# Scalar-engine scheduling of the mid-stream normalisation around the hand-over from the cross-attention turns to the feed-forward steps

A Trainium2 kernel in raw Bass, reviewed for correctness before it was run.

## The reference

~~~python
import numpy as np
import jax
import jax.numpy as jnp
def _softmax(x, axis=-1):
    return jax.nn.softmax(x, axis=axis)
def _gelu(x):
    return jax.nn.gelu(x, approximate=True)
def _silu(x):
    return jax.nn.silu(x)
def _sigmoid(x):
    return jax.nn.sigmoid(x)
def _layernorm(x, axis=-1, eps=1e-05):
    m = jnp.mean(x, axis=axis, keepdims=True)
    v = jnp.var(x, axis=axis, keepdims=True)
    return (x - m) / jnp.sqrt(v + eps)
def _scatter_add(tgt, idx, src, axis=0):
    return tgt.at[idx].add(src)
def _segment_sum(src, seg, n):
    return jax.ops.segment_sum(src, seg, n)
kernel_name = 'mk_flamingo_gated_d1_seqx_r4_0e9701'
def setup_inputs(seed: int=0):
    np.random.seed(seed)
    _w = jnp.asarray
    def _rec_inputs():
        import jax
        import jax.numpy as jnp
        _rk = jax.random.key(seed)
        x = -0.0003929 + 0.9999 * jax.random.normal(jax.random.fold_in(_rk, 1), (8, 256, 256), jnp.float32)
        _lenS = 256 - jax.random.randint(jax.random.fold_in(_rk, 7), (8,), 0, max(1, 256 // 4) + 1, jnp.int32)
        _lenS2 = 256 - jax.random.randint(jax.random.fold_in(_rk, 8), (8,), 0, max(1, 256 // 4) + 1, jnp.int32)
        _ctx_1024P = jax.random.normal(jax.random.fold_in(_rk, 11), (8, 16, 256), jnp.float32)
        _ctx_1024c = jax.random.dirichlet(jax.random.fold_in(_rk, 511), 0.3 * jnp.ones((16,), jnp.float32), (8, 256))
        _ctx_1024t = jnp.einsum('bsk,bkd->bsd', _ctx_1024c, _ctx_1024P)
        _ctx_1024t = _ctx_1024t * jax.lax.rsqrt(jnp.mean(jnp.square(_ctx_1024t)) + 1e-12) * 0.953939
        ctx_1024 = 2.81802e-05 + 1.00001 * (_ctx_1024t + 0.3 * jax.random.normal(jax.random.fold_in(_rk, 611), (8, 256, 256), jnp.float32))
        _validS = jnp.arange(256)[None, :] < _lenS[:, None]
        _validS2 = jnp.arange(256)[None, :] < _lenS2[:, None]
        _causal = jnp.tril(jnp.ones((256, 256), dtype=bool))
        mask_BxSxS2_ik1 = jnp.where(jnp.broadcast_to(_validS2[:, None, :], (8, 256, 256)), 1, 0).astype(jnp.int32)
        _g = jax.random.normal(jax.random.fold_in(_rk, 9001), (2, 1), jnp.float32)
        _g = jnp.sign(_g) * jnp.maximum(jnp.abs(_g), 1.0) + (_g == 0) * 1.0
        g_xattn = _g[0]
        g_ffn = _g[1]
        return (x, ctx_1024, mask_BxSxS2_ik1, g_xattn, g_ffn)
    x, ctx_1024, mask_BxSxS2_ik1, g_xattn, g_ffn = _rec_inputs()
    def _L0_xattn_setup():
        import jax, jax.numpy as jnp
        import numpy as np
        B, L, H = (8, 512, 256)
        SCALE = float(np.sqrt(H))
        EPS = 1e-05
        key = jax.random.key(seed)
        ks = jax.random.split(key, 12)
        s = 1.0 / np.sqrt(H)
        return {'queries': jax.random.normal(ks[0], (B, L, H), jnp.float32), 'keys': jax.random.normal(ks[1], (B, L, H), jnp.float32), 'values': jax.random.normal(ks[2], (B, L, H), jnp.float32), 'mask': jax.random.randint(ks[3], (B, L, L), 0, 2, jnp.int32), 'Wq': jax.random.normal(ks[4], (H, H), jnp.float32) * s, 'bq': jnp.zeros((H,), jnp.float32), 'Wk': jax.random.normal(ks[5], (H, H), jnp.float32) * s, 'bk': jnp.zeros((H,), jnp.float32), 'Wv': jax.random.normal(ks[6], (H, H), jnp.float32) * s, 'bv': jnp.zeros((H,), jnp.float32), 'ln_gamma': jnp.ones((H,), jnp.float32), 'ln_beta': jnp.zeros((H,), jnp.float32)}
    _L0_xattn_all = _L0_xattn_setup()
    _L0_xattn_in = {k: v for k, v in _L0_xattn_all.items() if k in ('Wq', 'bq', 'Wk', 'bk', 'Wv', 'bv', 'ln_gamma', 'ln_beta')}
    del _L0_xattn_all
    def _L0_ffn_setup():
        import jax, jax.numpy as jnp
        import numpy as np
        DIM = 256
        DEPTH = 2
        HEADS = 8
        DIM_HEAD = 64
        WINDOW = 128
        INNER = HEADS * DIM_HEAD
        HID = int(DIM * 4 * 2 / 3)
        B, N = (2, 2048)
        QK_SCALE = 8.0
        def shift_token(t):
            t1, t2 = jnp.split(t, 2, axis=-1)
            t2 = jnp.pad(t2, ((0, 0), (1, 0), (0, 0)))[:, :-1]
            return jnp.concatenate([t1, t2], axis=-1)
        def l2norm(t):
            return t / jnp.clip(jnp.linalg.norm(t, axis=-1, keepdims=True), 1e-12)
        def rotate_half(x):
            x1, x2 = jnp.split(x, 2, axis=-1)
            return jnp.concatenate([-x2, x1], axis=-1)
        def rotary_xpos(q, k):
            n = q.shape[-2]
            half_idx = jnp.arange(0, DIM_HEAD, 2, dtype=jnp.float32)
            inv_freq = 1.0 / 10000.0 ** (half_idx / DIM_HEAD)
            t = jnp.arange(n, dtype=jnp.float32)
            freqs = t[:, None] * inv_freq[None, :]
            freqs = jnp.concatenate([freqs, freqs], axis=-1)
            base = (half_idx + 0.4 * DIM_HEAD) / (1.4 * DIM_HEAD)
            power = (t - n // 2) / float(WINDOW // 2)
            scale = base[None, :] ** power[:, None]
            scale = jnp.concatenate([scale, scale], axis=-1)
            cos, sin = (jnp.cos(freqs), jnp.sin(freqs))
            q = q * cos * scale + rotate_half(q) * sin * scale
            k = k * cos / scale + rotate_half(k) * sin / scale
            return (q, k)
        def local_attention(q, k, v):
            b, h, n, d = q.shape
            w = n // WINDOW
            bq = q.reshape(b, h, w, WINDOW, d) * QK_SCALE
            bk = k.reshape(b, h, w, WINDOW, d)
            bv = v.reshape(b, h, w, WINDOW, d)
            def look_around(t):
                p = jnp.pad(t, ((0, 0), (0, 0), (1, 0), (0, 0), (0, 0)))
                return jnp.concatenate([p[:, :, :w], p[:, :, 1:]], axis=3)
            bk, bv = (look_around(bk), look_around(bv))
            bt = jnp.arange(n).reshape(w, WINDOW)
            btp = jnp.pad(bt, ((1, 0), (0, 0)), constant_values=-1)
            btk = jnp.concatenate([btp[:w], btp[1:]], axis=1)
            sim = jnp.einsum('bhwid,bhwjd->bhwij', bq, bk)
            i = bt[:, :, None]
            j = btk[:, None, :]
            mask = (i < j) | (i > j + WINDOW) | (j == -1)
            sim = jnp.where(mask, -jnp.finfo(sim.dtype).max, sim)
            attn = jax.nn.softmax(sim, axis=-1)
            out = jnp.einsum('bhwij,bhwjd->bhwid', attn, bv)
            return out.reshape(b, h, n, d)
        def _layer(x, wqkv, qs, ksc, wo, lg, lb, w1, b1, w2, b2):
            b, n, _ = x.shape
            h = shift_token(x)
            qkv = h @ wqkv
            q, k, v = jnp.split(qkv, 3, axis=-1)
            to_heads = lambda t: t.reshape(b, n, HEADS, DIM_HEAD).transpose(0, 2, 1, 3)
            q, k, v = (to_heads(q), to_heads(k), to_heads(v))
            q = l2norm(q) * qs
            k = l2norm(k) * ksc
            q, k = rotary_xpos(q, k)
            o = local_attention(q, k, v)
            o = o.transpose(0, 2, 1, 3).reshape(b, n, INNER)
            x = x + o @ wo
            h = shift_token(x)
            mu = h.mean(-1, keepdims=True)
            var = h.var(-1, keepdims=True)
            h = (h - mu) / jnp.sqrt(var + 1e-05) * lg + lb
            h = h @ w1 + b1
            a, g = jnp.split(h, 2, axis=-1)
            h = a * jax.nn.gelu(g, approximate=False)
            x = x + h @ w2 + b2
            return x
        key = jax.random.key(seed)
        ks = jax.random.split(key, 6)
        return {'x': jax.random.normal(ks[0], (B, N, DIM), jnp.float32), 'wqkv': jax.random.normal(ks[1], (DEPTH, DIM, 3 * INNER), jnp.float32) * 0.02, 'q_scale': jnp.ones((DEPTH, DIM_HEAD), jnp.float32), 'k_scale': jnp.ones((DEPTH, DIM_HEAD), jnp.float32), 'wo': jax.random.normal(ks[2], (DEPTH, INNER, DIM), jnp.float32) * 0.02, 'ln_g': jnp.ones((DEPTH, DIM), jnp.float32), 'ln_b': jnp.zeros((DEPTH, DIM), jnp.float32), 'w1': jax.random.normal(ks[3], (DEPTH, DIM, 2 * HID), jnp.float32) * 0.02, 'b1': jnp.zeros((DEPTH, 2 * HID), jnp.float32), 'w2': jax.random.normal(ks[4], (DEPTH, HID, DIM), jnp.float32) * 0.02, 'b2': jnp.zeros((DEPTH, DIM), jnp.float32)}
    _L0_ffn_all = _L0_ffn_setup()
    _L0_ffn_in = {k: v for k, v in _L0_ffn_all.items() if k in ('wqkv', 'q_scale', 'k_scale', 'wo', 'ln_g', 'ln_b', 'w1', 'b1', 'w2', 'b2')}
    del _L0_ffn_all
    return {'x': x, 'ctx_1024': ctx_1024, 'mask_BxSxS2_ik1': mask_BxSxS2_ik1, 'g_xattn': g_xattn, 'g_ffn': g_ffn, 'L0_xattn_Wq': _L0_xattn_in['Wq'], 'L0_xattn_bq': _L0_xattn_in['bq'], 'L0_xattn_Wk': _L0_xattn_in['Wk'], 'L0_xattn_bk': _L0_xattn_in['bk'], 'L0_xattn_Wv': _L0_xattn_in['Wv'], 'L0_xattn_bv': _L0_xattn_in['bv'], 'L0_xattn_ln_gamma': _L0_xattn_in['ln_gamma'], 'L0_xattn_ln_beta': _L0_xattn_in['ln_beta'], 'L0_ffn_wqkv': _L0_ffn_in['wqkv'], 'L0_ffn_q_scale': _L0_ffn_in['q_scale'], 'L0_ffn_k_scale': _L0_ffn_in['k_scale'], 'L0_ffn_wo': _L0_ffn_in['wo'], 'L0_ffn_ln_g': _L0_ffn_in['ln_g'], 'L0_ffn_ln_b': _L0_ffn_in['ln_b'], 'L0_ffn_w1': _L0_ffn_in['w1'], 'L0_ffn_b1': _L0_ffn_in['b1'], 'L0_ffn_w2': _L0_ffn_in['w2'], 'L0_ffn_b2': _L0_ffn_in['b2']}
def reference(x, ctx_1024, mask_BxSxS2_ik1, g_xattn, g_ffn, L0_xattn_Wq, L0_xattn_bq, L0_xattn_Wk, L0_xattn_bk, L0_xattn_Wv, L0_xattn_bv, L0_xattn_ln_gamma, L0_xattn_ln_beta, L0_ffn_wqkv, L0_ffn_q_scale, L0_ffn_k_scale, L0_ffn_wo, L0_ffn_ln_g, L0_ffn_ln_b, L0_ffn_w1, L0_ffn_b1, L0_ffn_w2, L0_ffn_b2):
    import jax
    import jax.numpy as jnp
    def _L0_xattn_ref(queries, keys, values, mask, Wq, bq, Wk, bk, Wv, bv, ln_gamma, ln_beta):
        import jax, jax.numpy as jnp
        import numpy as np
        B, L, H = (8, 512, 256)
        SCALE = float(np.sqrt(H))
        EPS = 1e-05
        Q = queries @ Wq + bq
        K = keys @ Wk + bk
        V = values @ Wv + bv
        scores = jnp.einsum('bik,bjk->bij', Q, K) / SCALE
        scores = jnp.where(mask == 0, -jnp.inf, scores)
        probs = jax.nn.softmax(scores, axis=-1)
        context = jnp.einsum('bij,bjk->bik', probs, V)
        mu = jnp.mean(context, axis=-1, keepdims=True)
        var = jnp.var(context, axis=-1, keepdims=True)
        normed = (context - mu) * jax.lax.rsqrt(var + EPS)
        return normed * ln_gamma + ln_beta
    def _L0_ffn_ref(x, wqkv, q_scale, k_scale, wo, ln_g, ln_b, w1, b1, w2, b2):
        import jax, jax.numpy as jnp
        import numpy as np
        DIM = 256
        DEPTH = 2
        HEADS = 8
        DIM_HEAD = 64
        WINDOW = 128
        INNER = HEADS * DIM_HEAD
        HID = int(DIM * 4 * 2 / 3)
        B, N = (2, 2048)
        QK_SCALE = 8.0
        def shift_token(t):
            t1, t2 = jnp.split(t, 2, axis=-1)
            t2 = jnp.pad(t2, ((0, 0), (1, 0), (0, 0)))[:, :-1]
            return jnp.concatenate([t1, t2], axis=-1)
        def l2norm(t):
            return t / jnp.clip(jnp.linalg.norm(t, axis=-1, keepdims=True), 1e-12)
        def rotate_half(x):
            x1, x2 = jnp.split(x, 2, axis=-1)
            return jnp.concatenate([-x2, x1], axis=-1)
        def rotary_xpos(q, k):
            n = q.shape[-2]
            half_idx = jnp.arange(0, DIM_HEAD, 2, dtype=jnp.float32)
            inv_freq = 1.0 / 10000.0 ** (half_idx / DIM_HEAD)
            t = jnp.arange(n, dtype=jnp.float32)
            freqs = t[:, None] * inv_freq[None, :]
            freqs = jnp.concatenate([freqs, freqs], axis=-1)
            base = (half_idx + 0.4 * DIM_HEAD) / (1.4 * DIM_HEAD)
            power = (t - n // 2) / float(WINDOW // 2)
            scale = base[None, :] ** power[:, None]
            scale = jnp.concatenate([scale, scale], axis=-1)
            cos, sin = (jnp.cos(freqs), jnp.sin(freqs))
            q = q * cos * scale + rotate_half(q) * sin * scale
            k = k * cos / scale + rotate_half(k) * sin / scale
            return (q, k)
        def local_attention(q, k, v):
            b, h, n, d = q.shape
            w = n // WINDOW
            bq = q.reshape(b, h, w, WINDOW, d) * QK_SCALE
            bk = k.reshape(b, h, w, WINDOW, d)
            bv = v.reshape(b, h, w, WINDOW, d)
            def look_around(t):
                p = jnp.pad(t, ((0, 0), (0, 0), (1, 0), (0, 0), (0, 0)))
                return jnp.concatenate([p[:, :, :w], p[:, :, 1:]], axis=3)
            bk, bv = (look_around(bk), look_around(bv))
            bt = jnp.arange(n).reshape(w, WINDOW)
            btp = jnp.pad(bt, ((1, 0), (0, 0)), constant_values=-1)
            btk = jnp.concatenate([btp[:w], btp[1:]], axis=1)
            sim = jnp.einsum('bhwid,bhwjd->bhwij', bq, bk)
            i = bt[:, :, None]
            j = btk[:, None, :]
            mask = (i < j) | (i > j + WINDOW) | (j == -1)
            sim = jnp.where(mask, -jnp.finfo(sim.dtype).max, sim)
            attn = jax.nn.softmax(sim, axis=-1)
            out = jnp.einsum('bhwij,bhwjd->bhwid', attn, bv)
            return out.reshape(b, h, n, d)
        def _layer(x, wqkv, qs, ksc, wo, lg, lb, w1, b1, w2, b2):
            b, n, _ = x.shape
            h = shift_token(x)
            qkv = h @ wqkv
            q, k, v = jnp.split(qkv, 3, axis=-1)
            to_heads = lambda t: t.reshape(b, n, HEADS, DIM_HEAD).transpose(0, 2, 1, 3)
            q, k, v = (to_heads(q), to_heads(k), to_heads(v))
            q = l2norm(q) * qs
            k = l2norm(k) * ksc
            q, k = rotary_xpos(q, k)
            o = local_attention(q, k, v)
            o = o.transpose(0, 2, 1, 3).reshape(b, n, INNER)
            x = x + o @ wo
            h = shift_token(x)
            mu = h.mean(-1, keepdims=True)
            var = h.var(-1, keepdims=True)
            h = (h - mu) / jnp.sqrt(var + 1e-05) * lg + lb
            h = h @ w1 + b1
            a, g = jnp.split(h, 2, axis=-1)
            h = a * jax.nn.gelu(g, approximate=False)
            x = x + h @ w2 + b2
            return x
        for l in range(DEPTH):
            x = _layer(x, wqkv[l], q_scale[l], k_scale[l], wo[l], ln_g[l], ln_b[l], w1[l], b1[l], w2[l], b2[l])
        return x
    x = x + jnp.tanh(g_xattn[0]) * _L0_xattn_ref(_layernorm(x, axis=-1), ctx_1024, ctx_1024, mask_BxSxS2_ik1, L0_xattn_Wq, L0_xattn_bq, L0_xattn_Wk, L0_xattn_bk, L0_xattn_Wv, L0_xattn_bv, L0_xattn_ln_gamma, L0_xattn_ln_beta)
    x = x + jnp.tanh(g_ffn[0]) * _L0_ffn_ref(_layernorm(x, axis=-1), L0_ffn_wqkv, L0_ffn_q_scale, L0_ffn_k_scale, L0_ffn_wo, L0_ffn_ln_g, L0_ffn_ln_b, L0_ffn_w1, L0_ffn_b1, L0_ffn_w2, L0_ffn_b2)
    return x
_drawn_inputs = setup_inputs
def setup_inputs(seed=0):
    import zlib
    import numpy as np
    out = dict(_drawn_inputs(seed))
    spreads = {'L0_xattn_bq': (0.0, 0.34),
     'L0_xattn_bk': (0.0, 0.8),
     'L0_xattn_bv': (0.0, 0.1),
     'L0_xattn_ln_gamma': (1.0, 0.2),
     'L0_xattn_ln_beta': (0.0, 0.1),
     'L0_ffn_q_scale': (1.0, 0.6),
     'L0_ffn_k_scale': (1.0, 0.6),
     'L0_ffn_ln_g': (1.0, 0.2),
     'L0_ffn_ln_b': (0.0, 0.513),
     'L0_ffn_b1': (0.0, 0.1),
     'L0_ffn_b2': (0.0, 0.1)}
    factors = {}
    for name, (base, spread) in spreads.items():
        noise = np.random.default_rng([zlib.crc32(name.encode()), seed]).standard_normal(out[name].shape)
        drawn = base * np.exp(spread * noise) if base else spread * noise
        out[name] = jnp.asarray(drawn.astype(out[name].dtype))
    for name, factor in factors.items():
        out[name] = (out[name] * factor).astype(out[name].dtype)
    return out
~~~

## The kernel before

This version failed with a data race:

~~~text
RaceCondition: Single-core race (core 0)
WRITE(arena) without proper synchronization with prior op WRITE(arena) which is Activation instruction #110, but this WRITE is only synchronized with Activation instructions through #108.
Prior Instruction I-3025 : ACT Activation wait:S[y_stored]>=96 out=[dt.float32@arena_set+8192:[[10240, 128], [1, 256]]] in=[dt.float32@arena_set+7680:[[10240, 128], [1, 256]], dt.float32@mid_mr_set:[[2, 128], [1, 1]], dt.float32@xrs_set+4:[[6, 128], [1, 1]], 0] func=ActivationFunctionType.Identity  update:S[y_done_x]++1
Current Instruction I-3029 : ACT Activation wait:S[y_stored]>=96 out=[dt.float32@arena_set+8192:[[10240, 128], [1, 256]]] in=[dt.float32@arena_set+7680:[[10240, 128], [1, 256]], dt.float32@mid_mr_set:[[2, 128], [1, 1]], dt.float32@xrs_set+4:[[6, 128], [1, 1]], 0] func=ActivationFunctionType.Identity  update:S[y_done_x]++1
~~~

Parts that the change does not touch are left out, as marked.

~~~python
from contextlib import ExitStack
import concourse.bass as bass
from concourse import mybir
P = 128
F32 = mybir.dt.float32
F32R = mybir.dt.float32r
I32 = mybir.dt.int32
ALU = mybir.AluOpType
ACT = mybir.ActivationFunctionType
AX = mybir.AxisListType
NEG = -1.0e30
LN_EPS = 1e-5
L2_EPS2 = 1e-24
HEADS, DH = 8, 64
QK_SCALE = 8.0
FMAX_DMA = 16
def wait(eng, semaphore, value):
    if isinstance(value, int) and value <= 0:
        return
    eng.wait_ge(semaphore, value)
def wait_apart(eng, passed, *waits):
    for semaphore, value in waits:
        wait(eng, semaphore, value)
    eng.sem_inc(passed, 1)
def build(nc, x, ctx_in, mask, g_xattn, g_ffn, Wq, bq, Wk, bk, Wv, bv, ln_gamma, ln_beta,
          wqkv, q_scale, k_scale, wo, ln_g, ln_b, w1, b1, w2, b2, rot_tab, win_mask, ident_in, shift_in, out):
    NB, S, D = x.shape
    T = S // P
    KC = D // P
    DEPTH = wqkv.shape[0]
    INNER = HEADS * DH
    PAIRS = HEADS // 2
    HID = w2.shape[1]
    HC = (HID + P - 1) // P
    HT = HID - (HC - 1) * P
    hrows = [P] * (HC - 1) + [HT]
    HF = HID - HT
    GT = P // 2
    W1C = 2 * HF + GT + HT
    STEPS = DEPTH * NB
    XSCALE = float(D) ** -0.5
    YTC = S + 3
    NS, SB = 4, 3
    assert S == 2 * P and D == 2 * P and DEPTH == 2
    xmid = nc.dram_tensor("xmid", [NB, P, T * D], F32, kind="Internal").ap()
    ystream = nc.dram_tensor("ystream", [STEPS, P, T * D], F32, kind="Internal").ap()
    st = ExitStack()
    with st:
        def sb(name, shape, dt=F32):
            return st.enter_context(nc.sbuf_tensor(name, shape, dt))
        def sem(name):
            return st.enter_context(nc.semaphore(name))
# ... lines 53 to 73 left out
        XTILES = 17
# ... lines 75 to 123 left out
        ps = st.enter_context(nc.psum_tensor("ps", [P, 8, 512], F32))
# ... lines 125 to 172 left out
        FIRST = 4
# ... lines 174 to 337 left out
        def _(pe):
# ... lines 339 to 438 left out
            def step(s, la, lf):
# ... lines 440 to 525 left out
                        h = 2 * pair + j
                        mm(b[j * DH:(j + 1) * DH, 0:S], vs[:, 0, h * DH:(h + 1) * DH], pT[:, h % 4, P:3 * P],
                           start=True, stop=False)
                    for j in range(2):
                        h = 2 * pair + j
                        mm(b[j * DH:(j + 1) * DH, P:S], vs[:, 1, h * DH:(h + 1) * DH], pT[:, h % 4, 0:P],
                           start=False, stop=True).then_inc(pv_mm, 1)
                def down(n):
                    t, c = n // HC, n % HC
                    if t == 0:
                        pe.wait_ge(u_done, HC * f + c + 1)
                    o = bank(7)[:, t * D:(t + 1) * D]
                    if c < HC - 1:
                        last = split_product(o, lambda a: u[a][:, c, t * P:(t + 1) * P],
                                             lambda a: w2_hl[a][:, c, :], c == 0, False)
                    else:
                        for a in range(2):
                            last = mm(o, u[0][:, c, t * P:(t + 1) * P], w2_hl[a][:, c, :], start=False, stop=(a == 1))
                    if n == T * HC - 1:
                        last.then_inc(dn_mm, 1)
                def shift_rows():
                    pe.wait_ge(x1_done, s)
                    wait(pe, res_done, f)
                    o = bank(7)[:, 0:T * P].rearrange("p (t n) -> p t n", t=T)
                    mm(o[:, 0, :], shift[:, 0:P], x1[:, 0, P:D], start=True, stop=True)
                    mm(o[:, 1, :], shift[:, 0:P], x1[:, 1, P:D], start=True, stop=False)
                    mm(o[:, 1, :], shift[:, P:2 * P], x1[:, 0, P:D], start=False, stop=True).then_inc(sh_mm, 1)
                A, F = la is not None, lf is not None
                first = isinstance(s, int) and s == 0
                if first:
                    score(NB - 1)
                if A:
                    project(0, (0,))
                if F:
                    shift_rows()
                if A:
                    project(0, (1,))
                if first:
                    transpose_probs(NB - 1)
                if A:
                    project(1, (0, 1))
                    project(0, (2,))
                if first:
                    weigh_values(NB - 1)
                if F:
                    pe.wait_ge(hn_done, s)
                    transpose_rows(hn, 7).then_inc(h_tr, 1)
                if A:
                    project(1, (2,))
                if first:
                    bias_products(0)
                if F:
                    up(0)
                    up(1)
                if A:
                    tr_heads(0, 0)
                if F:
                    up(2)
                if A:
                    tr_heads(0, 1)
                if F:
                    for c in range(3, HC - 1):
                        up(c)
                if A:
                    tr_heads(1, 0)
                    tr_heads(1, 1)
                if F:
                    up(HC - 1)
                n = 0
                def downs(upto):
                    nonlocal n
                    while F and n < upto:
                        down(n)
                        n += 1
                if A:
                    pe.wait_ge(q_done, s + 1)
                    pe.wait_ge(k_done, T * s + 1)
                    pe.wait_ge(v_done, T * (s + 1))
                    scores_own(0)
                    pe.wait_ge(q1_done, s + 1)
                    pe.wait_ge(k_done, T * (s + 1))
                    scores_both(0)
                    downs(5)
                    for h in range(HEADS + 1):
                        if h in (0, 1, 3):
                            scores_own((h + 3) // 2)
                            scores_both((h + 3) // 2)
                        if h == 0:
                            downs(7)
                        if h < HEADS:
                            tr_probs(h)
                        if isinstance(s, int) and s == 1 and h == HEADS - 1:
                            bias_products(1)
                        downs(min(10, 7 + (h + 1) // 2))
                        if h and h % 2 == 0 and h < HEADS:
                            weighted(h // 2 - 1)
                    downs(T * HC)
                    if not (isinstance(s, int) and s == STEPS - 1):
                        pe.wait_ge(ynext_in, 16 * (s + 2))
                        pe.wait_ge(mn_done, T * HEADS * (s + 1))
                        transpose_rows(y_next, 0).then_inc(y_tr, 1)
                    weighted(PAIRS - 1)
                downs(T * HC)
                if A:
                    pe.wait_ge(mn_done, T * HEADS * (s + 1))
                    if isinstance(s, int) and s in (0, NB):
                        pe.wait_ge(wa_low, FIRST * (la + 1))
                    if isinstance(s, int) and s == 1:
                        pe.wait_ge(b1_done, 6)
                    for t in range(T):
                        for c in range(PAIRS):
                            if t == 0:
                                pe.wait_ge(o_done, PAIRS * s + c + 1)
                            last = split_product(bank(2)[:, t * D:(t + 1) * D],
                                                 lambda a: oT[a][:, c, t * P:(t + 1) * P],
                                                 lambda a: wo_hl[a][:, c, :], c == 0, c == PAIRS - 1)
                    last.then_inc(wo_mm, 1)
            run_steps(pe, step)
        @block.scalar
        def _(act):
            A = nc.scalar.activation
            def high_part(l, part, i):
                loaded, made = {"wa": (wa_in, wa_high), "wb": (wb_in, wb_high), "wc": (wc_in, wc_high)}[part]
                act.wait_ge(loaded, 16 * {"wa": 2, "wb": WB_PARTS, "wc": 2}[part] * (l + 1))
                if l and part == "wa":
                    act.wait_ge(wo_mm, NB)
                if l and part == "wc":
                    act.wait_ge(dn_mm, NB)
                if part == "wb":
                    act.wait_ge(w1_scaled, KC * l + i + 1)
                    if l:
                        act.wait_ge(up_mm, HC * NB)
                full, high, low = pieces(l, part)[i]
                A(high, full, ACT.Copy).then_inc(made, 1)
                if part == "wc" and i == 1:
                    A(w2_hl[0][GT:GT + HT, HC - 1, :], full, ACT.Copy).then_inc(w2_copied, 1)
            def turn(b, project, weigh, finish, ahead):
                def projected(i):
                    mm_done, done, dst, j = ((k_mm, kT_x, xkT, 1), (q_mm, qT_x, xqT, 0))[i]
                    act.wait_ge(mm_done, b + 1)
                    wait(act, s_mm, b)
                    if isinstance(b, int) and b == 0:
                        act.wait_ge(cst_in, 16 * 7)
                    for m in range(KC):
                        A(dst[:, m, :], halves(2 + i)[:, m, :], ACT.Identity,
                          bias=bqk[:, j, m:m + 1]).then_inc(done, 1)
                if project:
                    act.wait_ge(c_tr, b + 1)
                    wait(act, v_mm, b)
                    A(cT, halves(0), ACT.Copy).then_inc(cT_done, 1)
                    act.wait_ge(xn_tr, b + 1)
                    wait(act, q_mm, b)
                    A(xnT, halves(1), ACT.Copy).then_inc(xnT_done, 1)
                if b >= 3:
                    normalise_mid(b - 3)
                if weigh:
                    act.wait_ge(nbx, b)
                    wait(act, rlx, b - 1)
                    wait(act, p_tr, b - 1)
                    for t in range(T):
                        A(xp[:, t, :], xs[:, t, :], ACT.Exp, bias=xnb[:, t:t + 1], scale=XSCALE,
                          accum_out=xl[:, t:t + 1]).then_inc(exp_x, 1)
                if project:
                    projected(0)
                if ahead:
                    normalise_input(b + 1)
                if weigh:
                    act.wait_ge(p_tr, b)
                    wait(act, ctx_mm, b - 1)
                    A(xpT, halves(6), ACT.Copy).then_inc(pT_x, 1)
                if 2 <= b < 2 + FIRST:
                    high_part(0, "wa", b - 2)
                elif b == 6:
                    high_part(0, "wc", 0)
                    high_part(0, "wc", 1)
                if project:
                    projected(1)
            def normalise_input(n):
                act.wait_ge(x_shift, n + 1)
                wait(act, xn_tr, n)
                for t in range(T):
                    A(xn[:, t, :], x_in[:, t, :], ACT.Identity, bias=xmr[:, t:t + 1],
                      scale=xrs[:, 0, t:t + 1]).then_inc(xn_done, 1)
            def normalise_mid(n):
                act.wait_ge(mid_shift, n + 1)
                wait(act, y_stored, 16 * n)
                for t in range(T):
                    A(y_new[:, t, :], x_mid[:, t, :], ACT.Identity, bias=mid_mr[:, t:t + 1],
                      scale=xrs[:, 2, t:t + 1]).then_inc(y_done_x, 1)
            def evac_yT(n):
                act.wait_ge(y_tr, n)
                dst = yT[0][:].rearrange("p (k c) -> p k c", c=YTC)[:, :, 0:S]
                A(dst, halves(0), ACT.Copy).then_inc(yT_high, 1)
            def between(b):
                if b == 1:
                    A(tg[:], g_in[:], ACT.Tanh).then_inc(tanh_done, 1)
                    act.wait_ge(touch_set, 1)
                if b == NB:
                    act.wait_ge(zeros_set, ZEROS)
                    evac_yT(1)
                if b == NB + 1:
                    normalise_mid(NB - 2)
            normalise_input(0)
            run_x(act, turn, between)
            def step(s, la, lf):
                f = s - 1
                def squares(t, j):
                    act.wait_ge(qk_mm, 2 * (T * s + t) + j + 1)
                    wait(act, ss_done, 2 * (T * s + t) + j - 1)
                    i = 0 if t == 0 else 3
                    A(sqb[:, j * INNER:(j + 1) * INNER], bank(i + j), ACT.Square).then_inc(sq_done, 1)
                def values(t):
                    act.wait_ge(v_mm2, T * s + t + 1)
                    wait(act, pv_mm, HEADS * s)
                    A(vs[:, t, :], bank(2 + 4 * t), ACT.Copy).then_inc(v_done, 1)
                def gelu(c):
                    act.wait_ge(up_mm, HC * f + c + 1)
                    wait(act, u_raw, HC * f + max(0, c - 1))
                    r = hrows[c]
                    if c < HC - 1:
                        A(gl[:, c % 2, :], ps[:, 5 + c % 2, S:2 * S], ACT.Gelu,
                          bias=b1_sb[:, lf, 1, c:c + 1]).then_inc(gl_done, 1)
                    else:
                        A(gl[0:r, c % 2, :], ps[GT:GT + r, 5 + c % 2, 0:S], ACT.Gelu,
                          bias=b1_sb[GT:GT + r, lf, 1, c:c + 1]).then_inc(gl_done, 1)
                def high_u(c):
                    act.wait_ge(u_raw, HC * f + c + 1)
                    r = hrows[c]
                    A(u[0][0:r, c, :], u_full[c % 4][0:r, :], ACT.Copy).then_inc(u_high, 1)
                def queries_T():
                    act.wait_ge(qk_tr, 2 * T * s + 1)
                    wait(act, s_mm2, HEADS * s)
                    A(qT[:, :, 0:P], bank(0).rearrange("p (c n) -> p c n", c=PAIRS), ACT.Copy).then_inc(q_done, 1)
                def keys_T(t):
                    i = 0 if t == 0 else 3
                    act.wait_ge(qk_tr, 2 * (T * s + t) + 2)
                    A(kT[:, :, t * P:(t + 1) * P], bank(i + 1).rearrange("p (c n) -> p c n", c=PAIRS),
                      ACT.Copy).then_inc(k_done, 1)
                def exps(h):
                    act.wait_ge(mn_done, T * (HEADS * s + h + 1))
                    if h >= NS:
                        act.wait_ge(pt_tr, HEADS * s + h - NS + 1)
                    wait(act, rl_done, HEADS * s)
                    for t, (a, b) in enumerate(((0, P), (P, 3 * P))):
                        A(pr[:, h % NS, a:b], sm[:, h % NS, a:b], ACT.Exp, bias=mn[:, h, t:t + 1],
                          scale=-1.0, accum_out=ls[:, h, t:t + 1]).then_inc(e_done, 1)
                def probs_T(h):
                    act.wait_ge(pt_tr, HEADS * s + h + 1)
                    wait(act, pv_mm, HEADS * s + (h - 2 if h % 2 == 0 else h - 3) if h >= 4 else HEADS * s)
                    A(pT[:, h % 4, :], bank(3 + h % 2)[:, 0:3 * P], ACT.Copy).then_inc(pT_done, 1)
                def heads_out(pair):
                    act.wait_ge(pv_mm, HEADS * s + 2 * pair + 2)
                    wait(act, wo_mm, s)
                    A(oT[0][:, pair, :], bank(5 + pair % 2)[:, 0:S], ACT.Copy).then_inc(o_high, 1)
                if isinstance(s, int) and s == NB:
                    for i in range(FIRST):
                        high_part(1, "wa", i)
                def normalise_rows():
                    act.wait_ge(sh_mm, s)
                    act.wait_ge(hshift_done, s)
                    wait(act, h_tr, f)
                    wait(act, u_done, HC * f)
                    for t in range(T):
                        for i, half in enumerate((x1[:, t, 0:P], bank(7)[:, t * P:(t + 1) * P])):
                            last = A(hn[:, t, i * P:(i + 1) * P], half, ACT.Identity,
                                     bias=hmr[:, t:t + 1], scale=hrs[:, t:t + 1])
                    last.then_inc(hn_done, 1)
                if la is not None:
                    squares(0, 0)
                    squares(0, 1)
                    squares(1, 0)
                if lf is not None:
                    normalise_rows()
                if la is not None:
                    squares(1, 1)
                    values(0)
                if lf is not None:
                    act.wait_ge(h_tr, s)
                    wait(act, up_mm, HC * f)
                    A(hT[0][:], halves(7), ACT.Copy).then_inc(hT_high, 1)
                    A(table_touch[:, 1:2], table_touch[:, 0:1], ACT.Gelu)
                if la is not None:
                    values(1)
                if lf is not None:
                    gelu(0)
                    gelu(1)
                    high_u(0)
                if la is not None:
                    queries_T()
                if lf is not None:
                    gelu(2)
                if la is not None:
                    keys_T(0)
                if lf is not None:
                    high_u(1)
                    gelu(3)
                    high_u(2)
                    gelu(4)
                    high_u(3)
                if la is not None:
                    keys_T(1)
                if lf is not None:
                    high_u(4)
                    gelu(5)
                if isinstance(s, int) and s == 0:
                    high_part(0, "wb", 0)
                    high_part(0, "wb", 1)
                if la is not None:
                    A(table_touch[:, 1:2], table_touch[:, 0:1], ACT.Exp)
                    exps(0)
                    exps(1)
                    for h in range(HEADS):
                        if h + 2 < HEADS:
                            exps(h + 2)
                        probs_T(h)
                        if h >= 3 and h % 2:
                            heads_out((h - 3) // 2)
                        if isinstance(s, int) and s == NB and h in (3, 5):
                            high_part(1, "wb", (h - 3) // 2)
                    if not (isinstance(s, int) and s == STEPS - 1):
                        evac_yT(s + 2)
                    heads_out(PAIRS - 1)
                if isinstance(s, int) and s == NB:
                    high_part(1, "wc", 0)
                    high_part(1, "wc", 1)
            run_steps(act, step)
        @block.vector
        def _(dve):
            V = nc.vector
            V.memset(nhalf[:], -0.5).then_inc(nhalf_set, 1)
            V.memset(table_touch[:], 0.0).then_inc(touch_set, 1)
            def statistics(kind, n, values):
                for t in range(T):
                    V.bn_stats(xst[:, kind, t, :], values[:, t, :]).then_inc(stats[kind], 1)
                for t in range(T):
                    wait_apart(dve, dve_passed, (stats[kind], T * n + t + 1))
                    V.bn_aggr(xmv[:, kind, t, :], xst[:, kind, t, :]).then_inc(var[kind], 1)
            def context(b):
                dve.wait_ge(ctx_mm, b + 1)
                statistics(1, b, halves(7))
                dve.wait_ge(var[1], T * (b + 1))
                for t in range(T):
                    V.scalar_tensor_tensor(xc[:, t, :], halves(7)[:, t, :], xmv[:, 1, t, 0:1], gam_bc[:],
                                           ALU.subtract, ALU.mult).then_inc(xc_done, 1)
            def add_context(b):
                dve.wait_ge(xc_done, T * (b + 1))
                dve.wait_ge(rstd_done[1], b + 1)
                dve.wait_ge(xrb_done, b + 1)
                wait(dve, xmid_stored, 16 * b)
                wait(dve, y_done_x, T * b)
                for t in range(T):
                    last = V.scalar_tensor_tensor(x_mid[:, t, :], xc[:, t, :], xrs[:, 1, t:t + 1],
                                                  x_res[:, t, :], ALU.mult, ALU.add)
                last.then_inc(xmid_done, 1)
            def mid_statistics(b):
                dve.wait_ge(xmid_done, b + 1)
                wait(dve, mid_neg, b)
                statistics(2, b, x_mid)
            def input_statistics(n):
                dve.wait_ge(x_loaded, 16 * (n + 1))
                wait(dve, x_neg, n)
                statistics(0, n, x_in)
            def turn(b, project, weigh, finish, ahead):
                if not weigh and finish:
                    return
                if weigh:
                    wait(dve, ctx_mm, b - 1)
                    dve.wait_ge(v_mm, b)
                    V.tensor_tensor(xv, halves(4), bv_bc[:].unsqueeze(1).to_broadcast([P, T, D]),
                                    ALU.add).then_inc(v_x, 1)
                if weigh:
                    wait_apart(dve, dve_passed, (s_mm, b), (mb_done, b),
                               (exp_x, T * (b - 1)))
                    for t in range(T):
                        V.tensor_tensor_reduce(xs[:, t, :], halves(5)[:, t, :], mbias[:, t, :], 1.0, NEG,
                                               ALU.add, ALU.max, xmx[:, t:t + 1]).then_inc(smax, 1)
                    dve.wait_ge(smax, T * b)
                    V.tensor_scalar(xnb[:], xmx[:], -XSCALE, None, ALU.mult).then_inc(nbx, 1)
                if project:
                    dve.wait_ge(m_loaded, 16 * (b + 1))
                    wait(dve, smax, T * b)
                    V.tensor_scalar(mbias, m_in, 0, NEG, ALU.is_equal, ALU.mult).then_inc(mb_done, 1)
                if ahead:
                    input_statistics(b + 1)
                if finish:
                    context(b - 2)
                    add_context(b - 2)
                    mid_statistics(b - 2)
            def low_part(l, part, i):
                made, ready, n = {"wa": (wa_high, wa_low, FIRST), "wb": (wb_high, wb_low, KC)}[part]
                full, high, low = pieces(l, part)[i]
                dve.wait_ge(made, n * l + i + 1)
                V.tensor_tensor(low, full, high.bitcast(F32), ALU.subtract).then_inc(ready, 1)
            def fold_offset(l):
                dve.wait_ge(b1_mm, l + 1)
                sums = ps[:, b1_bank[l], 0:2 * HC].rearrange("p (h c) -> p h c", h=2)
                V.tensor_tensor(b1_sb[:, l, :, 0:HC - 1], b1_sb[:, l, :, 0:HC - 1], sums[:, :, 0:HC - 1],
                                ALU.add).then_inc(b1_done, 1)
                for half, q in enumerate((0, GT)):
                    b = b1_sb[q:q + HT, l, half, HC - 1:HC]
                    V.tensor_tensor(b, b, sums[q:q + HT, 0, HC - 1:HC], ALU.add).then_inc(b1_done, 1)
            def low_yT(n):
# ... lines 928 to 942 left out
            H = DH // 2
            dve.wait_ge(prep_done, 2 + 3 * DEPTH)
            def step(s, la, lf):
# ... lines 946 to 1014 left out
                A, F = la is not None, lf is not None
# ... lines 1016 to 1123 left out
        def _(pool):
            G = nc.gpsimd
# ... lines 1126 to 1187 left out
            def turning_tables(l):
                pool.wait_ge(rot_in, 16 * 5)
                H = DH // 2
# ... lines 1191 to 1284 left out
CONSTS = 16 * 16
WB_PARTS = 4
ZEROS = 6
# ... lines 1288 to 1308 left out
_INS = ['x', 'ctx_1024', 'mask_BxSxS2_ik1', 'g_xattn', 'g_ffn', 'L0_xattn_Wq', 'L0_xattn_bq', 'L0_xattn_Wk',
# ... lines 1310 to 1312 left out
def kernel(**inputs):
# ... lines 1314 to 1320 left out
    args = [nc.dram_tensor(n, a.shape, mybir.dt.from_np(a.dtype), kind="ExternalInput").ap()
            for n, a in arrays.items()]
    out = nc.dram_tensor("out", arrays['x'].shape, F32, kind="ExternalOutput").ap()
# ... lines 1324 to 1327 left out
~~~

## The change

The cross-attention phase runs as a skewed pipeline: turn `b` projects batch `b`, weighs batch `b-1`, finishes batch `b-2`, and ScalarE writes the normalised rows of batch `b-3` into `y_new`. The change removes a separate call of `normalise_mid` from the `between` hook, so that the turns alone issue this work. Each batch that ScalarE owns is then normalised once and counted once on `y_done_x`.

~~~diff
--- before.py
+++ after.py
@@ -722,10 +722,8 @@
                     act.wait_ge(touch_set, 1)
                 if b == NB:
                     act.wait_ge(zeros_set, ZEROS)
                     evac_yT(1)
-                if b == NB + 1:
-                    normalise_mid(NB - 2)
             normalise_input(0)
             run_x(act, turn, between)
             def step(s, la, lf):
                 f = s - 1
~~~

## The check

The check is the build for the chip, then a run in the instruction-level simulator with its race detector on. The run must end, and the outputs must be finite and agree with the reference within bounds. The ways it can end:

A. it passes
B. a data race: two accesses to the same memory (SBUF, PSUM or DRAM) that nothing orders, a PSUM bank conflict among them
C. a semaphore race: a wait that different increments can meet, or an increment or clear that is not ordered with a wait and can change what the wait sees
D. deadlock or hang: instructions wait on each other for ever, whether the build finds the cycle, the simulator stops, or the run times out
E. NaN or inf turns up in an output or on the way
F. wrong values: finite, but they differ from the reference by more than the check allows
G. a read of memory that was never written or still holds another tile's data, or an access out of bounds
H. the build refuses the kernel: no space, an operand or instruction that the hardware rules do not allow, or a check of the builder such as low-precision accumulation
I. the chip stops the program with an error

## The review, before the run

**What the race message fixes.** With `NB = 8`, both writes wait for `y_stored >= 96`, which is `16 * n` with n = 6. Both have the t = 0 operands (`mid_mr` offset 0, `xrs` offset 4). They lie four instructions apart, exactly one call of two waits and two activations. So n = 6 ran twice back to back: once from `between(9)` and once from `if b >= 3: normalise_mid(b - 3)` in turn 9.

Counting activations supports this:
- `normalise_input(0)` gives 2, and turns 0 to 7 end at 103.
- `evac_yT(1)` plus turn 8 add 6, giving 109.
- The first n = 6 write is therefore #110, as the message says.

Synchronisation "through #108" fits `between(b)` running before `turn(b)`. In that order the exps of turn 8 are #107 and #108, and `act.wait_ge(p_tr, b)` covers them. Turn 9 does reach ScalarE, so deleting the hook leaves n = 6 in place.

**y_new, write after write.** Call n waits `y_stored` at `16 * n`, so the store of n-1 has read the tile. The duplicate broke this because both calls waited for the same count. Calls 0 to 6 now each have their own threshold. Safe.

**x_mid, write after read.** `add_context(b)` waits `y_done_x` at `T * b`. For b = 7 that is 14, exactly seven calls of two increments. Before the change the extra pair ran ahead of the real count. Safe.

**Waits of the remaining call.** Turn 9 waits `mid_shift >= 7` and `y_stored >= 96`. The simulator had already issued both n = 6 writes, so these waits can be met. The path through `p_tr >= 8` in PE's step 0 was also reached.

**PSUM banks in PE step 0.** The last batch's score, transpose and value products are interleaved with `project`.
- Bank 4 held the cross-attention values. DVE reads them into `xv` before `smax`. `smax` leads to `nbx`, the exps and `transpose_probs(NB - 1)`, and only then does `project(1, (0, 1))` run.
- Bank 6 is copied by `A(xpT, halves(6), ACT.Copy)` with `pT_x`. The value product should wait on that before `project(1, (2,))`.
- Bank 7 has no feed-forward user in step 0, because `lf` is absent there.

The Trainium skill's page on PSUM makes a clash on one bank and quadrant an error, but these chains keep the users apart.

**Least trust: batch 7 (n = NB-1).** The visible ScalarE step never calls `normalise_mid(NB - 1)`. DVE's turn returns on `if not weigh and finish`, so its finish of batch 7 moves into step 0.
- If the turns end at b = 9, batch 7's rows must be normalised by DVE or Pool in the omitted step code. The deleted hook named `NB - 2`, which fits ScalarE owning only n = 0..6.
- If nobody writes batch 7, the duplicate was hiding a missing pair: 14 + 2 = 16 = `T * NB`. A store waiting for 16 would then hang.
- If the turns run to b = 10, ScalarE waits for `mid_shift >= 8` before its step-0 squares. That hangs if DVE needs those squares before `context(7)`.

The hook reads as a leftover for the last ScalarE-owned batch, so the first reading is the likeliest.

**Arena reuse.** `x_mid` sits at 7680 and `y_new` at 8192 of an arena of 10240 floats. Step buffers may share the arena while batch 7 still uses cross-attention tiles. The old run stopped before most of step 0, so this is unproven, and the race detector would catch an overlap that nothing orders.

**Shapes, dtypes, numerics.** Nothing changes. The duplicate would have written the same values from the same inputs, and its removal leaves no hole in `y_new` for n = 6.

Chances: A 0.67, B 0.13, C 0.03, D 0.10, E 0.01, F 0.03, G 0.01, H 0.01, I 0.01.

Forecast: A

## The result

The version passed the check.

## Why

The earlier run decides most of this. Its message shows two ScalarE writes of `y_new`, I-3025 and I-3029, with the same output, inputs and wait, `S[y_stored]>=96`. Since `normalise_mid` waits `16 * n`, both are n = 6. They lie one call apart: two activations and two waits.

**Why n = 6 ran twice.** `NB` is 8. Turn 9 reaches `normalise_mid(b - 3)`, which is n = 6, and the deleted hook called `normalise_mid(NB - 2)` at `b == NB + 1`, again n = 6. Counting from `normalise_input(0)`:
- ScalarE issues 103 activations through turn 7.
- `evac_yT(1)` and the five activations of turn 8 bring that to 109.
- The first n = 6 write is therefore #110, the number in the message.

The second call had nothing new to wait for, and the detector does not take program order between two ScalarE activations as ordering.

**Why one call per batch is ordered.** `wait(act, y_stored, 16 * n)` gives calls 0 to 6 the thresholds 0, 16, up to 96. By the code's count of one store per batch, each new write follows the store of the batch before. One call in turn 9 keeps the n = 6 rows written.

**`x_mid` and the counts.** ScalarE reads `x_mid` and DVE rewrites it behind `wait(dve, y_done_x, T * b)`. For batch 7 that is 14, which is seven calls of two increments. With the duplicate, 14 was already reached after the first n = 6 call. DVE's wait for batch 7 would then not by itself cover the second call's reads of `x_mid`. The old run stopped before reaching that wait, so this is not run.

**A nearby slip.** If the guard in `turn` had ended before b = 9, deleting the hook would have left `y_done_x` at 12. With the increments printed, DVE's wait for 14 would then never be met. That variant is not run; it is a reading of the code in which the deletion depends on the turn already covering n = 6.

**Past the old stopping point.** The old run ended at I-3029, so it says little about the steps. The passing run shows that batch 7 is normalised somewhere, that the steps drain, and that no race was reported on the arena or the PSUM banks.

**Not settled.** The code that normalises batch 7 is in lines left out, or in a further turn issued by `run_x`; the pass does not say which. The order of `between(b)` and `turn(b)` is not shown either. "Through #108" fits the hook coming first: #107 and #108 are then the exps of turn 8, which the wait on `p_tr` covers. The count of 110 holds in either order.

## On a chip

The Trainium skill's page "ScalarE: Activation LUTs" gives exp a budget of 400 ULP and advises measuring where a kernel needs better; no chip run is shown.

## The review in hindsight

The forecast was right. The step that decided it was counting the activations up to #110 and matching `16 * n` with 96, which identified the two writes as two calls of `normalise_mid(6)`, one from turn 9 and one from the hook. The review then used the old run again: since both writes had been issued, the waits of the remaining call could be met.

It rightly kept batch 7 as the place of least trust, because the visible code does not show who normalises it. The pass ruled out both hanging readings that the review listed.

One sentence is loose: "Before the change the extra pair ran ahead of the real count." The first n = 6 call already brings `y_done_x` to 14. DVE's wait of 14 for batch 7 did not by itself cover the extra pair's reads of `x_mid`. The lines `wait(dve, y_done_x, T * b)` and `.then_inc(y_done_x, 1)` show this, and the conclusion does not change.

## What to carry to other kernels

When both a loop body and a boundary hook can issue the same unit of work, tabulate which index each issues on every trip, and make sure each index occurs exactly once. A repeated call that waits on the same thresholds finds them already met, so those waits do not order its writes behind the first call, even on one engine. Before deleting one of the two calls, check that the remaining count still reaches every consumer's wait. A race message that prints wait values and instruction numbers can often be counted back to the exact trip.
